# A change to a kernel

A Trainium2 kernel in raw Bass. Each change is traced through the code before it is run; then its result is given, and at the end why.

## The inputs

The reference program's inputs, by name, type and shape:

~~~text
L0_attn_X: float32 [2, 4096, 256]
L0_attn_W_in: float32 [1288, 256]
L0_attn_conv_w: float32 [768, 4]
L0_attn_conv_b: float32 [768]
L0_attn_dt_bias: float32 [8]
L0_attn_A_log: float32 [8]
L0_attn_D: float32 [8]
L0_attn_norm_w: float32 [512]
L0_attn_W_out: float32 [256, 512]
L0_ffn_gate_w: float32 [256, 64]
L0_ffn_shared_gate_w: float32 [256, 1]
L0_ffn_shared_gate_up_w: float32 [256, 1024]
L0_ffn_shared_down_w: float32 [512, 256]
L0_ffn_expert_gate_up_w: float32 [64, 256, 256]
L0_ffn_expert_down_w: float32 [64, 128, 256]
~~~

## The kernel

This version passes the check below. Parts that the changes do not touch are left out, as marked.

~~~python
import numpy as np
import concourse.bass as bass
from concourse import mybir
from concourse.alu_op_type import AluOpType as ALU
from contextlib import ExitStack
F32 = mybir.dt.float32
F32R = mybir.dt.float32r
BF16 = mybir.dt.bfloat16
U32 = mybir.dt.uint32
ACT = mybir.ActivationFunctionType
AX = mybir.AxisListType
P = 128
NB, LEN, DM = 2, 4096, 256
STEPS = LEN // P
TILES = NB * STEPS
TOK = NB * LEN
KD = DM // P
DI, NH, HD, NS = 512, 8, 64, 128
CONV = DI + 2 * NS
CT = CONV // P
TAPS = 4
HALO = TAPS - 1
KI = DI // P
ZA = DI // 2 - NH
EPS = 1e-5
NE, TOPK, CAP = 64, 8, 128
FI, FS = 128, 512
ROW = DM + NE
NEVER = -3.0e38
HALF = P // 2
BOUND, GRID, BURIED = 128.0, 12288.0, 32768.0
def is_number(j):
    return isinstance(j, int)
def plain(v):
    return v.bitcast(F32)
def follows(step):
    return not is_number(step) or step > 0
def build(nc, x_d, w_in_d, conv_w_d, conv_b_d, dt_bias_d, a_log_d, d_d, norm_w_d, w_out_d,
          gate_d, sgate_d, sgu_d, sdown_d, egu_d, edown_d, out_d):
    tokens_d = nc.dram_tensor("token_table", (TOK + CAP, ROW), F32, kind="Internal").ap()
    routed_d = nc.dram_tensor("routed_sum", (TOK + CAP, DM), F32, kind="Internal").ap()
    counts_d = nc.dram_tensor("count_table", ((TILES + 1) * NE, P), F32, kind="Internal").ap()
    xnt_d = nc.dram_tensor("normed_transposed", (STEPS, P, KD * NB * P), F32, kind="Internal").ap()
    ctx = ExitStack()
    with ctx:
        def sb(name, shape, dt=F32):
            return ctx.enter_context(nc.sbuf_tensor(name, shape, dt))
        phase = []
        def sem(name):
            if not phase:
                phase.append(ExitStack())
            phase.append(phase[0].enter_context(nc.semaphore(name)))
            return phase[-1]
        def end_phase():
            numbers = sorted(s.num for s in phase[1:])
            starts = [n for n in numbers if n - 1 not in numbers]
            with nc.Block() as block:
                @block.sync
                def _(eng):
                    for n in starts:
                        end = n
                        while end in numbers:
                            end += 1
                        eng.sem_clear(range(n, end))
            phase.pop(0).close()
            phase.clear()
        def sems(name, n=2):
            return [sem(f"{name}{k}") for k in range(n)]
        x_all = sb("x_all", [P, NB, STEPS, DM])
        counts = sb("counts", [P, STEPS * P])
        shared_tanh = sb("shared_tanh", [P, NB, STEPS])
        identity = sb("identity", [P, P])
        upto = sb("upto", [P, P])
        beyond = sb("beyond", [P, P])
        ones = sb("ones", [P, P])
        upto_bf = sb("upto_bf", [P, P], BF16)
        identity_bf = sb("identity_bf", [P, P], BF16)
        later_bf = sb("later_bf", [P, P], BF16)
        count_now = sb("count_now", [P, 1])
        minus_half = sb("minus_half", [P, NB])
        bank = [ctx.enter_context(nc.psum_tensor(f"bank{k}", [P, 512], F32)) for k in range(6)]
        bank_s = ctx.enter_context(nc.psum_tensor("bank_s", [P, 2, 512], F32))
        bank += [bank_s[:, k, :] for k in range(2)]
        memory = ExitStack()
        arena = [memory.enter_context(nc.sbuf_tensor("mamba_arena", [P, 21250], F32)), 0]
        def view(*shape):
            n = int(np.prod(shape))
            v = arena[0][:, arena[1]:arena[1] + n]
            arena[1] += n
            assert arena[1] <= arena[0].shape[1], arena[1]
            names = "abcd"[:len(shape)]
            if len(shape) > 1:
                v = v.rearrange(f"p ({' '.join(names)}) -> p {' '.join(names)}",
                                **{k: s for k, s in zip(names[1:], shape[1:])})
            return v
# ... lines 96 to 109 left out
        decay = view(NB, NH, P)
        cb_b = view(2, NB, P)
        cb, b_tok = cb_b[:, 0], cb_b[:, 1]
# ... lines 113 to 131 left out
        logit = view(NB, NE + 1)
# ... lines 133 to 139 left out
        chosen = memory.enter_context(nc.sbuf_tensor("chosen", [P, NB, NE], BF16))
        def part(name, *shape):
            return memory.enter_context(nc.sbuf_tensor(name, [P, *shape], F32R))
        E_IN = 2 * DI + 2 * NS + NH
        w_in_hi, w_in_lo = part("w_in_hi", KD, E_IN), part("w_in_lo", KD, E_IN)
        xnt_hi, xnt_lo = part("xnt_hi", KD, NB, HALO + P), part("xnt_lo", KD, NB, HALO + P)
        run_moving = part("run_moving", NH, P)
        run_fixed = part("run_fixed", NB, P)
        head_of = memory.enter_context(nc.sbuf_tensor("head_of", [P, NH], F32))
        run_parts = memory.enter_context(nc.sbuf_tensor("run_parts", [P, 2, NB, 2, 2 * NH], F32))
        a_all = memory.enter_context(nc.sbuf_tensor("a_all", [P, 6 * NH], F32))
# ... lines 151 to 153 left out
        zeros = memory.enter_context(nc.sbuf_tensor("zeros", [P, ROW], F32))
# ... lines 155 to 162 left out
        with nc.Block() as block:
            @block.gpsimd
            def _(pool):
                for m, v in ((identity, 0.0), (upto, 1.0), (beyond, 1.0), (ones, 1.0), (minus_half, -0.5)):
                    nc.gpsimd.memset(m[:, :], v).then_inc(s_mem, 1)
                pool.wait_ge(s_mem, 5)
                nc.gpsimd.affine_select(out=identity[:, :], in_=identity[:, :], compare_op=ALU.not_equal,
                                        fill=1.0, base=0, pattern=[[-1, P]], channel_multiplier=1).then_inc(s_sel, 1)
                nc.gpsimd.affine_select(out=upto[:, :], in_=upto[:, :], compare_op=ALU.is_ge,
                                        fill=0.0, base=0, pattern=[[1, P]], channel_multiplier=-1).then_inc(s_sel, 1)
                nc.gpsimd.affine_select(out=beyond[:, :], in_=beyond[:, :], compare_op=ALU.is_gt,
                                        fill=0.0, base=0, pattern=[[-1, P]], channel_multiplier=1).then_inc(s_sel, 1)
            @block.vector
            def _(dve):
                nc.vector.memset(zeros[:, :], 0.0)
                for half_of in (xnt_hi, xnt_lo):
                    nc.vector.memset(plain(half_of[:, :, :, 0:HALO]), 0.0)
                nc.vector.memset(state, 0.0)
                nc.vector.memset(count_now[:, :], 0.0)
                dve.wait_ge(s_sel, 3)
                nc.vector.tensor_copy(upto_bf[:, :], upto[:, :])
                nc.vector.tensor_copy(identity_bf[:, :], identity[:, :])
                nc.vector.tensor_scalar(later_bf[:, :], beyond[:, :], -BURIED, None, ALU.mult)
                nc.vector.tensor_reduce(head_of[:, :], identity[:, :].rearrange("p (m h) -> p h m", h=NH), AX.X,
                                        ALU.add).then_inc(s_head, 1)
                nc.vector.memset(plain(run_fixed[:, :, :]), 0.0).then_inc(s_head, 1)
                dve.wait_ge(s_head, 2)
                for b in range(NB):
                    nc.vector.tensor_copy(run_fixed[32 * b:32 * b + 32, b, :], ones[32 * b:32 * b + 32, :])
                nc.vector.tensor_scalar(run_moving[HALF:P, :, :], head_of[HALF:P, :].unsqueeze(2).broadcast_to([HALF, NH, P]),
                                        -1.0, None, ALU.mult)
                dve.wait_ge(s_wraw, 16 * 8)
                nc.vector.tensor_copy(w_gate[:, :, NE], w_sgate)
                for k in range(KI):
                    nc.vector.tensor_scalar(w_out[:, k, :], w_out[:, k, :], norm_w[:, k, :], None, ALU.mult)
                dve.wait_ge(s_high, 1)
                nc.vector.tensor_tensor(w_in_lo[:, :, :], w_in_raw, plain(w_in_hi[:, :, :]), ALU.subtract)
                dve.wait_ge(s_alog, 1)
                nc.vector.tensor_scalar(a_neg, a_neg, -1.0, None, ALU.mult).then_inc(s_prep, 1)
            @block.scalar
            def _(act):
                act.wait_ge(s_wraw, 16 * 8)
                nc.scalar.activation(a_neg, a_neg, ACT.Exp).then_inc(s_alog, 1)
                act.wait_ge(s_wload, 16 * 4)
                nc.scalar.activation(w_in_hi[:, :, :], w_in_raw, ACT.Copy).then_inc(s_high, 1)
            @block.sync
            def _(sp_):
                sp_.dma_start(w_out, w_out_d.rearrange("(k p) m -> p k m", p=P)).then_inc(s_wraw, 16)
                sp_.dma_start(norm_w, norm_w_d.rearrange("p (k one) -> p k one", one=1)).then_inc(s_wraw, 16)
                sp_.dma_start(conv_w, conv_w_d).then_inc(s_wraw, 16)
                sp_.dma_start(conv_b, conv_b_d.rearrange("p (c one) -> p c one", one=1)).then_inc(s_wraw, 16)
                for b in range(NB):
                    sp_.dma_start(a_neg[:, b, :], a_log_d.partition_broadcast(P)).then_inc(s_wraw, 16)
                    sp_.dma_start(dt_bias[:, b, :], dt_bias_d.partition_broadcast(P)).then_inc(s_wload, 16)
                sp_.dma_start(d_skip, d_d.partition_broadcast(P)).then_inc(s_wraw, 16)
                sp_.dma_start(w_in_raw, w_in_d.rearrange("(k p) e -> p k e", p=P)).then_inc(s_wload, 16)
                sp_.dma_start(w_gate[:, :, 0:NE], gate_d.rearrange("(k p) e -> p k e", p=P)).then_inc(s_wload, 16)
                sp_.dma_start(w_sgate, sgate_d).then_inc(s_wraw, 16)
        def of_step(t, j):
            if is_number(j):
                return t[:, :, j]
            if len(t.shape) == 3:
                return t[:, :, bass.ds(j, 1)].rearrange("p b o -> p (b o)")
            return t[:, :, bass.ds(j, 1), :].rearrange("p b o d -> p b (o d)")
# ... lines 227 to 254 left out
        run_high = sem("run_high")
        run_split = sem("run_split")
        run_turned = sem("run_turned")
        projected0, projected1, projected2, projected3, projected4, projected5 = sem("projected0"), sem("projected1"), sem("projected2"), sem("projected3"), sem("projected4"), sem("projected5")
        newest0, newest2 = sem("newest0"), sem("newest2")
        tap1_0, tap1_1, tap0_2, tap1_2 = sem("tap1_0"), sem("tap1_1"), sem("tap0_2"), sem("tap1_2")
        conv_ready0, conv_ready1, conv_ready2 = sem("conv_ready0"), sem("conv_ready1"), sem("conv_ready2")
        xc_ready = sem("xc_ready")
        bc_ready = sem("bc_ready")
        gate_ready1, gate_ready0 = sem("gate_ready1"), sem("gate_ready0")
        cb_done = sem("cb_done")
        cb_ready = sem("cb_ready")
        x_turned0, x_turned1 = sem("x_turned0"), sem("x_turned1")
        x_tok_ready0, x_tok_ready1 = sem("x_tok_ready0"), sem("x_tok_ready1")
        xdt_ready0 = sem("xdt_ready0")
        xw_ready0, xw_ready1 = sem("xw_ready0"), sem("xw_ready1")
        skip_ready0, skip_ready1 = sem("skip_ready0"), sem("skip_ready1")
        seg_done0, seg_done1 = sem("seg_done0"), sem("seg_done1")
        exp_ready0, exp_ready1 = sem("exp_ready0"), sem("exp_ready1")
        mix_ready0, mix_ready1 = sem("mix_ready0"), sem("mix_ready1")
        read_done0, read_done1 = sem("read_done0"), sem("read_done1")
        inter_ready0 = sem("inter_ready0")
        state_decayed0 = sem("state_decayed0")
        state_ready0, state_ready1 = sem("state_ready0"), sem("state_ready1")
        intra_done0, intra_done1 = sem("intra_done0"), sem("intra_done1")
# ... lines 280 to 307 left out
        top_found = sem("top_found")
        max_ready = sem("max_ready")
        rest_ready = sem("rest_ready")
        chosen_ready = sem("chosen_ready")
        expd_ready = sem("expd_ready")
        counts_done = sem("counts_done")
        counts_ready = sem("counts_ready")
        picked_ready = sem("picked_ready")
        top_sum_ready = sem("top_sum_ready")
        top_inverse = sem("top_inverse")
        weights_ready = sem("weights_ready")
        stored_weights = sem("stored_weights")
        DEPTH_1, AHEAD = 5, 3
        def real(j):
            return not is_number(j) or 0 <= j < STEPS
        def flat(v):
            return v.rearrange("p h d -> p (h d)")
        def per_head(v):
            return v.unsqueeze(2).broadcast_to([P, NH, HD])
        def pipeline(eng, iteration):
            for i in range(DEPTH_1 + 2):
                iteration(i)
            with eng.Fori(DEPTH_1 + 2, STEPS - AHEAD) as i:
                iteration(i)
            for i in range(STEPS - AHEAD, STEPS + DEPTH_1):
                iteration(i)
        with nc.Block() as block:
            @block.sync
            def _(eng):
                def load(j):
                    eng.dma_start(of_step(x_all, j),
                                  x_d[:, bass.ds(j * P, P), :].rearrange("b p d -> p b d")).then_inc(x_loaded, 16)
                for j in range(AHEAD):
                    load(j)
                    eng.wait_ge(x_loaded, 16 * (j + 1))
                rows = (TOK + CAP) // P
                eng.dma_start(routed_d.rearrange("(p a) d -> p a d", p=P),
                              zeros[:, 0:DM].unsqueeze(1).broadcast_to([P, rows, DM])).then_inc(tables_zeroed, 16)
                eng.dma_start(tokens_d[TOK:TOK + CAP, :], zeros[:, :]).then_inc(tables_zeroed, 16)
                def iteration(i):
                    j0, j3, j4 = i, i - 3, i - 4
                    if real(i + AHEAD):
                        load(i + AHEAD)
                        eng.wait_ge(x_loaded, 16 * i + (16 * AHEAD + 16))
                        eng.nop(nofuse=True)
                    if real(j4):
                        eng.wait_ge(x2t_ready, j4 + 1)
                        eng.nop(nofuse=True)
                        eng.dma_start(xnt_d[bass.ds(j4, 1), :, :].rearrange("o p f -> (o p) f"), x2t.rearrange("p k b t -> p (k b t)")).then_inc(stored_xnt, 16)
                    if real(j3):
                        eng.wait_ge(x2_normed, j3 + 1)
                        eng.nop(nofuse=True)
                        for b in range(NB):
                            eng.dma_start(tokens_d[bass.ds(j3 * P + b * LEN, P), 0:DM], x2_norm[:, b, :]).then_inc(stored_rows, 16)
                    if real(j4):
                        eng.wait_ge(weights_ready, j4 + 1)
                        eng.nop(nofuse=True)
                        for b in range(NB):
                            eng.dma_start(tokens_d[bass.ds(j4 * P + b * LEN, P), DM:ROW], weights[:, b, :]).then_inc(stored_weights, 16)
                pipeline(eng, iteration)
                eng.wait_ge(tables_zeroed, 32)
                eng.wait_ge(stored_rows, 32 * STEPS)
                eng.wait_ge(stored_xnt, 16 * STEPS)
                eng.wait_ge(stored_weights, 32 * STEPS)
            @block.tensor
            def _(eng):
                def transpose(out, in_):
                    return nc.tensor.transpose(out, in_, identity[:, :])
                def terms(x, w):
                    return [(n, k, x[i], w[j]) for n, (k, i, j) in
                            enumerate((k, i, j) for k in range(KD) for i, j in ((0, 0), (0, 1), (1, 0)))]
                xnt, w_in, LAST = (xnt_hi, xnt_lo), (w_in_hi, w_in_lo), 3 * KD - 1
                def iteration(i):
                    j0, j1, j2, j3, j4 = i, i - 1, i - 2, i - 3, i - 4
                    if real(j1):
                        if is_number(j1) and real(j1):
                            eng.wait_ge(cb_ready, j1 + 1)
                        eng.wait_ge(xw_ready0, j1 + 1)
                        if real(j1 - 4):
# ... lines 387 to 406 left out
                        eng.wait_ge(x_normed, j0 + 1)
                        for b in range(NB):
                            for k in range(KD):
                                last = transpose(bank[3][:, (k * NB + b) * P:(k * NB + b + 1) * P], x_norm[:, b, k * P:(k + 1) * P])
                        last.then_inc(xn_turned, 1)
                    if real(j1):
                        eng.wait_ge(mix_ready0, j1 + 1)
                        for h in range(NH):
                            last = nc.tensor.matmul(bank[5][:, h * HD:(h + 1) * HD], decay[:, 0, h, :], xdt[:, 0, h, :], start=True, stop=True)
                        last.then_inc(intra_done0, 1)
                    if real(j1):
                        for q in range(2):
                            nc.tensor.matmul(bank_s[:, q, :], run_fixed[:, 1, :], run_moving[:, 4 * q:4 * q + 4, :].rearrange("p h t -> p (h t)"),
                                             start=True, stop=False)
                            last = nc.tensor.matmul(bank_s[:, q, :], identity_bf[:, :], later_bf[:, :].unsqueeze(1).broadcast_to([P, 4, P]),
                                                    start=False, stop=True)
                        last.then_inc(seg_done1, 1)
                    if real(j0):
                        eng.wait_ge(xnt_ready, j0 + 1)
                        for n, k, x, w in terms(xnt, w_in):
                            last = nc.tensor.matmul(bank[2][:, 0:NB * (HALO + P)], w[:, k, DI + NH + 1 * P:DI + NH + 2 * P], x[:, k].rearrange("p b t -> p (b t)"),
                                                    start=n == 0, stop=n == LAST)
                        last.then_inc(projected1, 1)
                    if real(j0):
                        if real(j0 - 4):
                            eng.wait_ge(logit_ready, j0 - 3)
                        for n, k, x, w in terms(xnt, w_in):
                            last = nc.tensor.matmul(bank[4][:, 0:NB * (HALO + P)], w[:, k, DI + NH + 0 * P:DI + NH + 1 * P], x[:, k].rearrange("p b t -> p (b t)"),
# ... lines 435 to 448 left out
                    if real(j0):
                        if real(j0 - 1):
                            eng.wait_ge(mix_ready1, j0)
                        for n, k, x, w in terms(xnt, w_in):
                            last = nc.tensor.matmul(bank[6][:, 0:NB * (HALO + P)], w[:, k, DI + NH + 2 * P:DI + NH + 3 * P], x[:, k].rearrange("p b t -> p (b t)"),
# ... lines 454 to 475 left out
                    if real(j1):
                        if is_number(j1) and real(j1):
                            eng.wait_ge(mix_ready1, j1 + 1)
                        for h in range(NH):
                            last = nc.tensor.matmul(bank[2][:, h * HD:(h + 1) * HD], decay[:, 1, h, :], xdt[:, 1, h, :], start=True, stop=True)
# ... lines 481 to 541 left out
                            last = transpose(bank[2][:, c * P:(c + 1) * P], xbc[:, c, 1, :])
                        last.then_inc(x_turned1, 1)
                    if real(j0):
                        eng.wait_ge(bc_ready, j0 + 1)
                        for b in range(NB):
                            nc.tensor.matmul(bank[3][:, b * P:(b + 1) * P], xbc[:, 4, b, :], xbc[:, 5, b, :], start=True, stop=True)
                        for b in range(NB):
                            last = transpose(bank[3][:, (NB + b) * P:(NB + b + 1) * P], xbc[:, 4, b, :])
                        last.then_inc(cb_done, 1)
                    if real(j0):
                        eng.wait_ge(x_tok_ready0, j0 + 1)
                        for q in range(2):
                            nc.tensor.matmul(bank_s[:, q, :], run_fixed[:, 0, :], run_moving[:, 4 * q:4 * q + 4, :].rearrange("p h t -> p (h t)"),
                                             start=True, stop=False)
                            last = nc.tensor.matmul(bank_s[:, q, :], identity_bf[:, :], later_bf[:, :].unsqueeze(1).broadcast_to([P, 4, P]),
                                                    start=False, stop=True)
                        last.then_inc(seg_done0, 1)
                    if real(j0):
                        if real(j0 - 1):
                            eng.wait_ge(state_ready1, j0)
                        nc.tensor.matmul(bank[4][:, :], xbc[:, 5, 0, :], flat(state[:, 0]), start=True, stop=True).then_inc(read_done0, 1)
                    if real(j3):
                        if real(j3 + 3):
                            eng.wait_ge(cb_ready, j3 + 4)
                        for b in range(NB):
                            for k in range(KD):
                                last = transpose(bank[3][:, (k * NB + b) * P:(k * NB + b + 1) * P], x2_norm[:, b, k * P:(k + 1) * P])
                        last.then_inc(x2_turned, 1)
# ... lines 570 to 572 left out
                        nc.tensor.matmul(bank[5][:, :], xbc[:, 5, 1, :], flat(state[:, 1]), start=True, stop=True).then_inc(read_done1, 1)
                pipeline(eng, iteration)
            @block.scalar
            def _(eng):
                def copy(out, in_):
                    return nc.scalar.activation(out, in_, ACT.Copy)
                def normalise(out, x, shift, scale):
                    for b in range(NB):
                        last = nc.scalar.activation(out[:, b, :], x[b], ACT.Identity, bias=shift[:, b:b + 1], scale=scale[:, b:b + 1])
                    return last
                def iteration(i):
                    j0, j1, j2, j3, j4 = i, i - 1, i - 2, i - 3, i - 4
                    nc.scalar.preload_act_table_set("natural_log_exp_and_others")
                    if real(j1):
                        eng.wait_ge(seg_done0, j1 + 1)
                        both = bank_s[:, :, :].rearrange("p q f -> p (q f)")
                        nc.scalar.activation(both, both, ACT.Exp).then_inc(exp_ready0, 1)
                    if real(j4):
                        if real(j4 - 1):
                            eng.wait_ge(stored_xnt, 16 * j4)
                        eng.wait_ge(x2_turned, j4 + 1)
                        copy(x2t.rearrange("p k b t -> p (k b t)"), bank[3][:, :]).then_inc(x2t_ready, 1)
                    if real(j0):
                        eng.wait_ge(x_shift, j0 + 1)
                        x_now = of_step(x_all, j0)
                        normalise(x_norm, [x_now[:, b, :] for b in range(NB)], shift_x, rs_x).then_inc(x_normed, 1)
                    if real(j0):
                        eng.wait_ge(xn_turned, j0 + 1)
                        copy(xnt_hi[:, :, :, HALO:], bank[3][:, :].rearrange("p (k b t) -> p k b t", k=KD, b=NB)).then_inc(xnt_high_ready, 1)
                    if real(j3):
                        if real(j3 - 1):
# ... lines 604 to 607 left out
                    if real(j4):
                        if is_number(j4) and real(j4):
                            eng.wait_ge(logits_done, j4 + 1)
                        copy(logit.rearrange("p b e -> p (b e)"), bank[4][:, 0:NB * (NE + 1)]).then_inc(logit_ready, 1)
                    if real(j1):
                        eng.wait_ge(seg_done1, j1 + 1)
# ... lines 614 to 618 left out
                    if real(j0):
                        eng.wait_ge(projected0, j0 + 1)
                        nc.scalar.activation(half[:, 0], bank[4][:, 0:NB * (HALO + P)].rearrange("p (b t) -> p b t", b=NB)[:, :, HALO:], ACT.Identity, bias=conv_b[:, 0, :], scale=conv_w[:, 0, TAPS - 1:TAPS]).then_inc(newest0, 1)
                    if real(j1):
                        if is_number(j1) and real(j1):
# ... lines 624 to 636 left out
                    if real(j0):
                        eng.wait_ge(projected2, j0 + 1)
                        nc.scalar.activation(half[:, 2], bank[6][:, 0:NB * (HALO + P)].rearrange("p (b t) -> p b t", b=NB)[:, :, HALO:], ACT.Identity, bias=conv_b[:, 2, :], scale=conv_w[:, 2, TAPS - 1:TAPS]).then_inc(newest2, 1)
                    if real(j0):
                        eng.wait_ge(projected4, j0 + 1)
# ... lines 642 to 645 left out
                    if real(j1):
                        eng.wait_ge(y_turned0, j1 + 1)
                        copy(yt[:, 0].rearrange("p c t -> p (c t)"), bank[4][:, :]).then_inc(yt_ready0, 1)
                    if real(j2):
                        if is_number(j2) and real(j2):
                            eng.wait_ge(o_shift, j2 + 1)
                        normalise(o_norm, [bank[0][:, b * DM:(b + 1) * DM] for b in range(NB)], shift_o, rs_o).then_inc(o_applied, 1)
                    if real(j4):
                        eng.wait_ge(max_ready, j4 + 1)
                        for b in range(NB):
                            last = nc.scalar.activation(expd[:, b, :], logit[:, b, 0:NE], ACT.Exp, bias=neg_max[:, b:b + 1])
                        last.then_inc(expd_ready, 1)
                    if real(j0):
                        if is_number(j0) and real(j0 - 1):
                            eng.wait_ge(xw_ready1, j0)
                        eng.wait_ge(sums_done, j0 + 1)
                        nc.scalar.activation(decays.rearrange("p q b h -> p (q b h)"), bank[4][:, 4 * NH:10 * NH], ACT.Exp).then_inc(decays_ready, 1)
                    nc.scalar.preload_act_table_set("silu_and_others")
                    if real(j0):
                        eng.wait_ge(z_projected1, j0 + 1)
                        nc.scalar.activation(gate_z[:, 0, ZA:DI], bank[0][:, 0:DI - ZA], ACT.Silu).then_inc(gate_ready1, 1)
                    if real(j0):
                        eng.wait_ge(run_turned, j0 + 1)
                        for b in range(NB):
                            rows = slice(HALF + 32 * b, HALF + 32 * b + 32)
                            copy(run_fixed[rows, b, :], bank[2][rows, 0:P])
                        for h in range(NH):
                            last = nc.scalar.activation(run_moving[0:HALF, h, :], bank[2][0:HALF, 0:P], ACT.Copy, scale=head_of[0:HALF, h:h + 1])
                        last
                    if real(j0):
# ... lines 676 to 687 left out
                    if real(j0):
                        eng.wait_ge(x_turned0, j0 + 1)
                        copy(flat(x_tok[:, 0]), bank[7][:, :]).then_inc(x_tok_ready0, 1)
                    if real(j0):
                        eng.wait_ge(x_turned1, j0 + 1)
                        copy(flat(x_tok[:, 1]), bank[2][:, :]).then_inc(x_tok_ready1, 1)
                    if real(j0):
                        eng.wait_ge(cb_done, j0 + 1)
                        copy(cb_b.rearrange("p q b t -> p (q b t)"), bank[3][:, :]).then_inc(cb_ready, 1)
                    if real(j1):
                        if is_number(j1) and real(j1):
                            eng.wait_ge(y_turned1, j1 + 1)
                        copy(yt[:, 1].rearrange("p c t -> p (c t)"), bank[5][:, :]).then_inc(yt_ready1, 1)
                    if real(j1):
                        nc.scalar.activation(squares, flat(y[:, 1]), ACT.Square, accum_out=square_sum[:, 1:2]).then_inc(squares_ready1, 1)
                    if real(j4):
                        nc.scalar.activation(of_step(shared_tanh, j4), logit[:, :, NE], ACT.Tanh, scale=0.5)
                pipeline(eng, iteration)
            @block.vector
            def _(eng):
                def tt(out, a, b, op):
                    return nc.vector.tensor_tensor(out, a, b, op)
                def iteration(i):
                    j0, j1, j2, j3, j4, j5 = i, i - 1, i - 2, i - 3, i - 4, i - 5
                    if real(j0):
                        eng.wait_ge(x_loaded, 16 * j0 + 16)
                        x_now = of_step(x_all, j0)
                        for b in range(NB):
                            last = nc.vector.bn_stats(st_x[:, b, :], x_now[:, b, :])
                        last.then_inc(x_stats, 1)
                    if real(j0):
# ... lines 719 to 732 left out
                        eng.wait_ge(read_done0, j1 + 1)
                        tt(y[:, 0], bank[4][:, :].rearrange("p (h d) -> p h d", h=NH), per_head(decays[:, 0, 0, :]), ALU.mult).then_inc(inter_ready0, 1)
                    if real(j0):
                        eng.wait_ge(x_scale, j0 + 1)
                        nc.vector.scalar_tensor_tensor(shift_x, mv_x[:, :, 0], -1.0, rs_x, ALU.mult, ALU.mult).then_inc(x_shift, 1)
                    if real(j1):
                        if real(j1 - 1):
                            eng.wait_ge(squares_ready1, j1)
                        eng.wait_ge(read_done1, j1 + 1)
                        tt(y[:, 1], bank[5][:, :].rearrange("p (h d) -> p h d", h=NH), per_head(decays[:, 0, 1, :]), ALU.mult)
                    if real(j1):
                        eng.wait_ge(exp_ready0, j1 + 1)
                        tt(decay[:, 0], bank_s[:, :, :].rearrange("p q (h t) -> p (q h) t", t=P),
                           cb[:, 0, :].unsqueeze(1).broadcast_to([P, NH, P]), ALU.mult).then_inc(mix_ready0, 1)
                    if real(j2):
                        eng.wait_ge(out_done1, j2 + 1)
                        for b in range(NB):
                            last = nc.vector.bn_stats(st_o[:, b, :], bank[0][:, b * DM:(b + 1) * DM])
                        last.then_inc(o_stats, 1)
                    if real(j3):
                        eng.wait_ge(x2_scale, j3 + 1)
                        nc.vector.scalar_tensor_tensor(shift_2, mv_2[:, :, 0], -1.0, rs_2, ALU.mult, ALU.mult).then_inc(x2_shift, 1)
                    if real(j0):
                        eng.wait_ge(xnt_high_ready, j0 + 1)
                        tt(xnt_lo[:, :, :, HALO:], bank[3][:, :].rearrange("p (k b t) -> p k b t", k=KD, b=NB), plain(xnt_hi[:, :, :, HALO:]), ALU.subtract).then_inc(xnt_ready, 1)
                    if real(j2):
# ... lines 759 to 772 left out
                        last.then_inc(top_found, 1)
                    if real(j4):
                        eng.wait_ge(top_found, j4 + 1)
                        eng.nop(nofuse=True)
                        for b in range(NB):
                            last = nc.vector.match_replace(rest[:, b, :], top8[:, b, :], logit[:, b, 0:NE], NEVER)
                        last.then_inc(rest_ready, 1)
                    if real(j1):
                        eng.wait_ge(state_decayed0, j1 + 1)
                        tt(state[:, 0], bank[1][:, :].rearrange("p (h d) -> p h d", h=NH), state[:, 0], ALU.add).then_inc(state_ready0, 1)
                    if real(j1):
                        eng.wait_ge(exp_ready1, j1 + 1)
                        tt(decay[:, 1], bank_s[:, :, :].rearrange("p q (h t) -> p (q h) t", t=P),
                           cb[:, 1, :].unsqueeze(1).broadcast_to([P, NH, P]), ALU.mult).then_inc(mix_ready1, 1)
                    if real(j0):
                        eng.wait_ge(newest0, j0 + 1)
                        nc.vector.scalar_tensor_tensor(half[:, 0], bank[4][:, 0:NB * (HALO + P)].rearrange("p (b t) -> p b t", b=NB)[:, :, 0:0 + P], conv_w[:, 0, 0:1],
                                                       half[:, 0], ALU.mult, ALU.add)
                        nc.vector.scalar_tensor_tensor(half[:, 1], bank[2][:, 0:NB * (HALO + P)].rearrange("p (b t) -> p b t", b=NB)[:, :, 0:0 + P], conv_w[:, 1, 0:1],
                                                       half[:, 1], ALU.mult, ALU.add)
                    if real(j2):
                        eng.wait_ge(o_scale, j2 + 1)
                        nc.vector.scalar_tensor_tensor(shift_o, mv_o[:, :, 0], -1.0, rs_o, ALU.mult, ALU.mult).then_inc(o_shift, 1)
                    if real(j4):
                        eng.wait_ge(rest_ready, j4 + 1)
                        tt(chosen[:, :, :], rest, logit[:, :, 0:NE], ALU.not_equal).then_inc(chosen_ready, 1)
                    if real(j0):
                        eng.wait_ge(z_projected0, j0 + 1)
# ... lines 801 to 839 left out
                    if real(j0):
                        eng.wait_ge(a_ready, j0 + 1)
                        nc.vector.tensor_scalar(sp["a_grid"], sp["a"], -BOUND, GRID, ALU.max, ALU.add).then_inc(a_grid, 1)
                    if real(j0):
                        eng.wait_ge(a_grid, j0 + 1)
                        nc.vector.tensor_scalar(steps_a[:, :, 0, :], sp["a_grid"], -GRID, None, ALU.add).then_inc(a_high, 1)
                    if real(j0):
                        eng.wait_ge(a_high, j0 + 1)
                        nc.vector.scalar_tensor_tensor(steps_a[:, :, 1, :], sp["a"], -BOUND, steps_a[:, :, 0, :], ALU.max, ALU.subtract).then_inc(a_split, 1)
                    if real(j0):
                        eng.wait_ge(newest2, j0 + 1)
# ... lines 851 to 925 left out
            def _(eng):
                def tt(out, a, b, op):
                    return nc.gpsimd.tensor_tensor(out, a, b, op)
                def iteration(i):
# ... lines 930 to 996 left out
                        if is_number(j4) and real(j4):
                            eng.wait_ge(chosen_ready, j4 + 1)
                        eng.wait_ge(expd_ready, j4 + 1)
                        tt(picked, expd, chosen[:, :, :], ALU.mult).then_inc(picked_ready, 1)
                    if real(j4):
                        if real(j4 - 1):
                            eng.wait_ge(stored_weights, 32 * j4)
                        eng.wait_ge(top_inverse, j4 + 1)
                        tt(weights, picked, top_inv.unsqueeze(2).broadcast_to([P, NB, NE]), ALU.mult).then_inc(weights_ready, 1)
                    if real(j0):
                        eng.wait_ge(xdt_ready0, j0 + 1)
                        tt(xw[:, 0], xdt[:, 0], per_head(decays[:, 1, 0, :]), ALU.mult).then_inc(xw_ready0, 1)
                pipeline(eng, iteration)
        end_phase()
        memory.close()
        arena[:] = sb("experts_arena", [P, 18700]), 0
        shared = view(NB, STEPS // 2, DM)
        wsgu_raw = shared[:, 1, 0:KD * 2 * FS // DM, :].rearrange("p (k a) d -> p k (a d)", k=KD)
        wsdown_raw = shared[:, 1, KD * 2 * FS // DM:][:, 0:FS // P, :]
        ends = view(STEPS)
        ends_before = (shared[:, 0, 0:STEPS * P // (2 * DM), :].rearrange("p a d -> p (a d)").bitcast(BF16)
                       .rearrange("p (i j) -> p i j", j=P))
        carry_from = view(P)
        fold = view(NE // 2).bitcast(BF16)
        chunk_of = view(NE)
# ... lines 1022 to 1112 left out
        def real(j, steps):
            return not is_number(j) or 0 <= j < steps
        def pipeline(eng, iteration, first, last, end):
            for i in range(first):
                iteration(i)
            if last > first:
                with eng.Fori(first, last) as i:
                    iteration(i)
            for i in range(last, end):
                iteration(i)
        def tile_of(t, b, j):
            return t[:, b, j, :] if is_number(j) else t[:, b, bass.ds(j, 1), :].rearrange("p o d -> p (o d)")
        def tokens_of(d, g):
            return d.rearrange("(b l) d -> b l d", b=NB)[:, bass.ds(g * P, P), :].rearrange("b p d -> p b d")
        with nc.Block() as block:
            @block.sync
            def _(eng):
# ... lines 1130 to 1214 left out
                for stored in (out_stored0, out_stored1, out_stored2, out_stored3):
                    eng.wait_ge(stored, 16 * (STEPS // 4))
            @block.tensor
            def _(eng):
                def transpose(out, in_):
                    return nc.tensor.transpose(out, in_, identity[:, :])
                def up_shared(out, c, v):
                    for f in range(2):
                        columns = slice(f * FS + c * P, f * FS + (c + 1) * P)
                        parts = [(w, x, k) for k in range(KD) for w, x in ((wsgu_hi, xt_hi[v]), (wsgu_hi, xt_lo[v]), (wsgu_lo, xt_hi[v]))]
                        for n, (w, x, k) in enumerate(parts):
                            last = nc.tensor.matmul(out[:, f * 256:(f + 1) * 256], w[:, k, columns], x[:, k, :],
                                                    start=n == 0, stop=n == len(parts) - 1)
                    return last
                def down_shared(out, b, v):
                    for c in range(FS // P):
                        for n, (x, w) in enumerate(((act_hi[v], wsdown_hi), (act_hi[v], wsdown_lo), (act_lo[v], wsdown_hi))):
                            last = nc.tensor.matmul(out[:, b * DM:(b + 1) * DM], x[:, c, b * P:(b + 1) * P], w[:, c, :],
                                                    start=c + n == 0, stop=c == FS // P - 1 and n == 2)
                    return last
# ... lines 1235 to 1354 left out
            def _(eng):
                def copy(out, in_):
                    return nc.scalar.activation(out, in_, ACT.Copy)
                eng.dma_start(wsgu_raw, sgu_d.rearrange("(k p) f -> p k f", p=P)).then_inc(wsgu_loaded, 16)
# ... lines 1359 to 1368 left out
                def iteration_r1(i):
# ... lines 1370 to 1372 left out
                    if real(j1, 16):
                        eng.wait_ge(act_ready2, j1 + 1)
                        copy(act_hi[0][:, 2], act_s[:, 0, 2]).then_inc(act_high2, 1)
                    if real(j1, 16):
                        eng.wait_ge(act_ready3, j1 + 1)
                        copy(act_hi[0][:, 3], act_s[:, 0, 3]).then_inc(act_high3, 1)
                    if real(j1, 16):
                        eng.wait_ge(act_ready0, j1 + 1)
                        copy(act_hi[0][:, 0], act_s[:, 0, 0]).then_inc(act_high0, 1)
                    if real(j1, 16):
                        eng.wait_ge(up_e_done0, j1 + 1)
                        nc.scalar.activation(silu_e[:, 0], bank[1][:, :].rearrange("p (m f j) -> p m f j", m=2, f=2)[:, :, 0, :], ACT.Silu).then_inc(silu_e_ready0, 1)
                    if real(j0, 16):
                        eng.wait_ge(xt_loaded, 16 * j0 + 16)
                        copy(xt_hi[0][:, :, :], xt[:, 0]).then_inc(xt_high, 1)
                    if real(j1, 16):
                        eng.wait_ge(rows_turned1, j1 + 1)
# ... lines 1390 to 1426 left out
                    if real(j0, 16):
                        eng.wait_ge(act_ready1, j0 + 1)
                        copy(act_hi[0][:, 1], act_s[:, 0, 1]).then_inc(act_high1, 1)
                    if real(j0, 16):
                        if is_number(j0) and real(j0, 16):
                            eng.wait_ge(up_done3, j0 + 1)
                        nc.scalar.activation(silu_s[:, 0, 3], bank[3][:, 0:NB * P], ACT.Silu).then_inc(silu_ready3, 1)
                    if real(j0, 16):
                        eng.wait_ge(rows_turned0, j0 + 1)
                        copy(rows_t[:, 0].rearrange("p m k j -> p (m k j)"), bank[0][:, :]).then_inc(rows_t_ready0, 1)
                pipeline(eng, iteration_r1, 4, 16, 18)
                def iteration_r2(i):
                    j0, j1, j2 = i, i - 1, i - 2
                    if real(j1, 8):
                        eng.wait_ge(m_act_ready0, j1 + 1)
                        copy(act_hi[1][:, 0], act_s[:, 1, 0]).then_inc(m_act_high0, 1)
                    if real(j1, 8):
                        eng.wait_ge(m_act_ready3, j1 + 1)
                        copy(act_hi[1][:, 3], act_s[:, 1, 3]).then_inc(m_act_high3, 1)
                    if real(j2, 8):
                        eng.wait_ge(f_shift0, j2 + 1)
# ... lines 1448 to 1450 left out
                    if real(j0, 8):
                        eng.wait_ge(xt_loaded, 16 * j0 + 272)
                        copy(xt_hi[0][:, :, :], xt[:, 0]).then_inc(xt_high, 1)
                    if real(j0, 8):
                        eng.wait_ge(m_xt_loaded, 16 * j0 + 16)
                        copy(xt_hi[1][:, :, :], xt[:, 1]).then_inc(m_xt_high, 1)
                    if real(j2, 8):
                        eng.wait_ge(f_shift2, j2 + 1)
# ... lines 1459 to 1467 left out
                    if real(j0, 8):
                        eng.wait_ge(act_ready0, j0 + 17)
                        copy(act_hi[0][:, 0], act_s[:, 0, 0]).then_inc(act_high0, 1)
                    if real(j0, 8):
                        eng.wait_ge(act_ready2, j0 + 17)
                        copy(act_hi[0][:, 2], act_s[:, 0, 2]).then_inc(act_high2, 1)
                    if real(j0, 8):
                        eng.wait_ge(up_done1, j0 + 17)
# ... lines 1476 to 1484 left out
                    if real(j0, 8):
                        eng.wait_ge(act_ready3, j0 + 17)
                        copy(act_hi[0][:, 3], act_s[:, 0, 3]).then_inc(act_high3, 1)
                    if real(j0, 8):
                        eng.wait_ge(m_up_done2, j0 + 1)
                        nc.scalar.activation(silu_s[:, 1, 2], bank[2][:, 0:NB * P], ACT.Silu).then_inc(m_silu_ready2, 1)
                    if real(j0, 8):
                        copy(act_hi[0][:, 1], act_s[:, 0, 1]).then_inc(act_high1, 1)
                    if real(j0, 8):
                        eng.wait_ge(m_up_done1, j0 + 1)
                        nc.scalar.activation(silu_s[:, 1, 1], bank[4][:, 0:NB * P], ACT.Silu).then_inc(m_silu_ready1, 1)
                    if real(j0, 8):
                        eng.wait_ge(m_act_ready2, j0 + 1)
                        copy(act_hi[1][:, 2], act_s[:, 1, 2]).then_inc(m_act_high2, 1)
                    if real(j0, 8):
                        eng.wait_ge(m_up_done0, j0 + 1)
                        nc.scalar.activation(silu_s[:, 1, 0], bank[1][:, 0:NB * P], ACT.Silu).then_inc(m_silu_ready0, 1)
                    if real(j0, 8):
                        eng.wait_ge(m_act_ready1, j0 + 1)
                        copy(act_hi[1][:, 1], act_s[:, 1, 1]).then_inc(m_act_high1, 1)
                    if real(j0, 8):
                        eng.wait_ge(m_up_done3, j0 + 1)
# ... lines 1507 to 1514 left out
            def _(eng):
                nc.vector.memset(carry_from[:, 0:NE], 0.0)
                nc.vector.tensor_copy(carry_from[:, NE:P], identity[:, 0:NE]).then_inc(carry_matrix, 1)
                nc.vector.tensor_tensor(fold, identity[:, 0:NE], identity[:, NE:P], ALU.add)
                eng.wait_ge(carry_moved, 1)
# ... lines 1520 to 1540 left out
                def iteration_r1(i):
# ... lines 1542 to 1617 left out
                    if real(j1, 16):
                        nc.vector.tensor_scalar(gate_s[:, 0, :], of_step(shared_tanh, j1), 1.0, 0.5, ALU.add, ALU.mult).then_inc(gate_ready, 1)
                    if real(j0, 16):
                        eng.wait_ge(silu_ready1, j0 + 1)
# ... lines 1622 to 1626 left out
                def iteration_r2(i):
# ... lines 1628 to 1646 left out
                    if real(j1, 8):
                        nc.vector.tensor_scalar(gate_s[:, 0, :], of_step(shared_tanh, 2 * j1 + 16), 1.0, 0.5, ALU.add, ALU.mult).then_inc(gate_ready, 1)
                    if real(j1, 8):
                        eng.wait_ge(routed_loaded0, 16 * j1 + 16)
# ... lines 1651 to 1667 left out
                    if real(j1, 8):
                        nc.vector.tensor_scalar(gate_s[:, 1, :], of_step(shared_tanh, 2 * j1 + 17), 1.0, 0.5, ALU.add, ALU.mult).then_inc(m_gate_ready, 1)
                    if real(j0, 8):
                        eng.wait_ge(f_added1, j0 + 1)
# ... lines 1672 to 1891 left out
def kernel(**inputs):
# ... lines 1893 to 1895 left out
    def by_partition(v):
        return np.moveaxis(v.reshape(-1, P, *v.shape[1:]), 1, 0)
# ... lines 1898 to 1908 left out
    args = [nc.dram_tensor(k, v.shape, mybir.dt.from_np(v.dtype), kind="ExternalInput").ap() for k, v in laid.items()]
    out = nc.dram_tensor("out_0", (NB, LEN, DM), F32, kind="ExternalOutput").ap()
# ... lines 1911 to 1914 left out
~~~

## The check

Each version is built for the chip and then run in the instruction-level simulator with its race detector on. The run must end, and the outputs must be finite and agree with the reference within bounds. A version can fail by a data race, a semaphore race, a deadlock, NaN or inf, wrong values, a read of memory that it has not written, or a refusal by the build. The simulator fills memory that was never written with NaN and refuses most reads of bytes that still belong to an earlier tile.

## Change 1, to the kernel above

~~~diff
--- before.py
+++ after.py
@@ -28,7 +28,8 @@
 ROW = DM + NE
 NEVER = -3.0e38
 HALF = P // 2
-BOUND, GRID, BURIED = 128.0, 12288.0, 32768.0
+BOUND, GRID = 128.0, 12288.0
+DECAY_TOP = 2.0
 def is_number(j):
     return isinstance(j, int)
 def plain(v):
@@ -74,8 +75,6 @@
         beyond = sb("beyond", [P, P])
         ones = sb("ones", [P, P])
         upto_bf = sb("upto_bf", [P, P], BF16)
-        identity_bf = sb("identity_bf", [P, P], BF16)
-        later_bf = sb("later_bf", [P, P], BF16)
         count_now = sb("count_now", [P, 1])
         minus_half = sb("minus_half", [P, NB])
         bank = [ctx.enter_context(nc.psum_tensor(f"bank{k}", [P, 512], F32)) for k in range(6)]
@@ -181,8 +180,6 @@
                 nc.vector.memset(count_now[:, :], 0.0)
                 dve.wait_ge(s_sel, 3)
                 nc.vector.tensor_copy(upto_bf[:, :], upto[:, :])
-                nc.vector.tensor_copy(identity_bf[:, :], identity[:, :])
-                nc.vector.tensor_scalar(later_bf[:, :], beyond[:, :], -BURIED, None, ALU.mult)
                 nc.vector.tensor_reduce(head_of[:, :], identity[:, :].rearrange("p (m h) -> p h m", h=NH), AX.X,
                                         ALU.add).then_inc(s_head, 1)
                 nc.vector.memset(plain(run_fixed[:, :, :]), 0.0).then_inc(s_head, 1)
@@ -264,6 +261,7 @@
         gate_ready1, gate_ready0 = sem("gate_ready1"), sem("gate_ready0")
         cb_done = sem("cb_done")
         cb_ready = sem("cb_ready")
+        cb_masked = sem("cb_masked")
         x_turned0, x_turned1 = sem("x_turned0"), sem("x_turned1")
         x_tok_ready0, x_tok_ready1 = sem("x_tok_ready0"), sem("x_tok_ready1")
         xdt_ready0 = sem("xdt_ready0")
@@ -416,10 +414,8 @@
                         last.then_inc(intra_done0, 1)
                     if real(j1):
                         for q in range(2):
-                            nc.tensor.matmul(bank_s[:, q, :], run_fixed[:, 1, :], run_moving[:, 4 * q:4 * q + 4, :].rearrange("p h t -> p (h t)"),
-                                             start=True, stop=False)
-                            last = nc.tensor.matmul(bank_s[:, q, :], identity_bf[:, :], later_bf[:, :].unsqueeze(1).broadcast_to([P, 4, P]),
-                                                    start=False, stop=True)
+                            last = nc.tensor.matmul(bank_s[:, q, :], run_fixed[:, 1, :], run_moving[:, 4 * q:4 * q + 4, :].rearrange("p h t -> p (h t)"),
+                                                    start=True, stop=True)
                         last.then_inc(seg_done1, 1)
                     if real(j0):
                         eng.wait_ge(xnt_ready, j0 + 1)
@@ -551,10 +547,8 @@
                     if real(j0):
                         eng.wait_ge(x_tok_ready0, j0 + 1)
                         for q in range(2):
-                            nc.tensor.matmul(bank_s[:, q, :], run_fixed[:, 0, :], run_moving[:, 4 * q:4 * q + 4, :].rearrange("p h t -> p (h t)"),
-                                             start=True, stop=False)
-                            last = nc.tensor.matmul(bank_s[:, q, :], identity_bf[:, :], later_bf[:, :].unsqueeze(1).broadcast_to([P, 4, P]),
-                                                    start=False, stop=True)
+                            last = nc.tensor.matmul(bank_s[:, q, :], run_fixed[:, 0, :], run_moving[:, 4 * q:4 * q + 4, :].rearrange("p h t -> p (h t)"),
+                                                    start=True, stop=True)
                         last.then_inc(seg_done0, 1)
                     if real(j0):
                         if real(j0 - 1):
@@ -742,8 +736,9 @@
                         tt(y[:, 1], bank[5][:, :].rearrange("p (h d) -> p h d", h=NH), per_head(decays[:, 0, 1, :]), ALU.mult)
                     if real(j1):
                         eng.wait_ge(exp_ready0, j1 + 1)
-                        tt(decay[:, 0], bank_s[:, :, :].rearrange("p q (h t) -> p (q h) t", t=P),
-                           cb[:, 0, :].unsqueeze(1).broadcast_to([P, NH, P]), ALU.mult).then_inc(mix_ready0, 1)
+                        eng.wait_ge(cb_masked, j1 + 1)
+                        nc.vector.scalar_tensor_tensor(decay[:, 0], bank_s[:, :, :].rearrange("p q (h t) -> p (q h) t", t=P), DECAY_TOP,
+                                                       cb[:, 0, :].unsqueeze(1).broadcast_to([P, NH, P]), ALU.min, ALU.mult).then_inc(mix_ready0, 1)
                     if real(j2):
                         eng.wait_ge(out_done1, j2 + 1)
                         for b in range(NB):
@@ -782,8 +777,8 @@
                         tt(state[:, 0], bank[1][:, :].rearrange("p (h d) -> p h d", h=NH), state[:, 0], ALU.add).then_inc(state_ready0, 1)
                     if real(j1):
                         eng.wait_ge(exp_ready1, j1 + 1)
-                        tt(decay[:, 1], bank_s[:, :, :].rearrange("p q (h t) -> p (q h) t", t=P),
-                           cb[:, 1, :].unsqueeze(1).broadcast_to([P, NH, P]), ALU.mult).then_inc(mix_ready1, 1)
+                        nc.vector.scalar_tensor_tensor(decay[:, 1], bank_s[:, :, :].rearrange("p q (h t) -> p (q h) t", t=P), DECAY_TOP,
+                                                       cb[:, 1, :].unsqueeze(1).broadcast_to([P, NH, P]), ALU.min, ALU.mult).then_inc(mix_ready1, 1)
                     if real(j0):
                         eng.wait_ge(newest0, j0 + 1)
                         nc.vector.scalar_tensor_tensor(half[:, 0], bank[4][:, 0:NB * (HALO + P)].rearrange("p (b t) -> p b t", b=NB)[:, :, 0:0 + P], conv_w[:, 0, 0:1],
@@ -1006,6 +1001,9 @@
                     if real(j0):
                         eng.wait_ge(xdt_ready0, j0 + 1)
                         tt(xw[:, 0], xdt[:, 0], per_head(decays[:, 1, 0, :]), ALU.mult).then_inc(xw_ready0, 1)
+                    if real(j0):
+                        eng.wait_ge(cb_ready, j0 + 1)
+                        tt(cb, cb, upto[:, :].unsqueeze(1).broadcast_to([P, NB, P]), ALU.mult).then_inc(cb_masked, 1)
                 pipeline(eng, iteration)
         end_phase()
         memory.close()
~~~

### Trace

1. The diff, hunk by hunk.
 - Constants: `BURIED` goes and `DECAY_TOP = 2.0` comes.
 - Setup buffers: `identity_bf` and `later_bf` go, as do the two vector instructions that fill them.
 - Semaphores: `cb_masked` is added.
 - Tensor queue, `seg_done1` and `seg_done0` groups: the second matmul per half of `bank_s` goes, and the first becomes `start=True, stop=True`.
 - Vector queue, both mixes: `tt` becomes `scalar_tensor_tensor` with `min` then `mult`. The batch 0 mix also waits `cb_masked >= j1 + 1`.
 - Pool queue, end of the iteration: wait `cb_ready >= j0 + 1`, multiply `cb` in place by `upto`, increment `cb_masked`.

2. What did the removed matmul do? `later_bf` is `-32768 * beyond`, and `beyond[p, t]` is 1 where p > t. The matmul with the identity therefore added -32768 at every s > t, and `Exp` returned 0 there. The other matmul gives run[t] - run[s]: each batch's 32 low rows of `run_fixed` are ones against `run_moving` rows holding run[t] per head, and its 32 high rows hold run[s] against `-head_of`. Entries with s <= t are untouched by the removal, since 0 was added to them.

3. Does the new mask cover the same entries? `upto` starts as ones and keeps 1 where `-p + t >= 0`, filling 0 elsewhere. `cb` comes from `matmul(bank[3][...], xbc[:, 4, b, :], xbc[:, 5, b, :])`, so its partition is the index of group 4 and its free axis that of group 5. That is the same [s, t] layout in which `bank_s` multiplies it. At p=5, t=4 the mask is 0; at p=5, t=5 it is 1; at p=0, t=127 it is 1. The support agrees with `beyond` complemented.

4. Can unmasked exponentials spoil the product? For s > t the exponent is run[t] - run[s], which is nonnegative and may reach the sum of a whole tile's decay. Each step is clamped at `-BOUND` = -128, so the code bounds the sum only by about 127 * 128 = 16256, and fp32 `Exp` overflows near 88.7. An infinity can then be written to `bank_s`. The vector instruction takes `min(value, 2.0)` first, giving 2, and then 2 * 0 = 0. The order `ALU.min, ALU.mult` avoids inf * 0, so no NaN follows. For s <= t the exponential is at most 1 apart from rounding, so the bound 2 does not cut it. What remains is an intermediate infinity in PSUM if the inputs decay fast enough. The inputs are not printed, and the Trainium skill does not say how a simulator treats it; the check as stated demands finite outputs. This stays open as a risk.

5. Are the operands legal? The mix reads one tensor from PSUM (`bank_s`) and one from SBUF (`cb`), within the Trainium skill's PSUM rule of at most one PSUM tensor input for VectorE. The scalar is an immediate. `bank_s` flattens to [128, 8, 128], matching the broadcast `cb` and `decay[:, b]`. The pool instruction reads `cb` [P, 2, 128] and `upto` broadcast to the same shape, and writes `cb`. All are SBUF, so the ban on PSUM for GpSimd is not touched.

6. Who orders the pool's read after the scalar's write? `copy(cb_b...)` increments `cb_ready`, and the pool waits `j0 + 1`: 1 for tile 0, 17 for tile 16, 32 for tile 31. `cb_b` is fp32, and its second half `b_tok` is not written by the pool. In-place multiplication uses equal addresses element by element, so each partition stays with its own core. `upto` was finished in the setup block.

7. Does the vector engine read masked data? Batch 0 waits `cb_masked >= j1 + 1`. At i=1 that is 1, posted by the pool at i=0; at i=17 it is 17; at i=32 it is 32. Batch 1 has no such wait, but it stands later on the same vector queue, whose earlier wait covers the single pool instruction writing both batches. The Trainium skill describes VectorE as strict FIFO, so the later instruction cannot begin before that wait passed.

8. Can the scalar overwrite `cb` for tile j while tile j-1 is still being masked or read? Before its `bank[6]` matmuls the tensor queue waits `mix_ready1 >= j0`, and `cb_done` comes later on that queue. The scalar copy waits `cb_done >= j0 + 1`. Thus tile 1's copy follows `mix_ready1 = 1`, which follows `cb_masked = 1`. The same chain holds for tile 16 (value 16) and tile 31 (value 31). Both the pool write and the vector reads are closed.

9. Is there a cycle of waits? The pool instruction stands last in its iteration. It needs `cb_ready` of tile i, hence `cb_done`, hence `bc_ready` and the tensor work of iteration i. The next consumer, the vector mix at i+1, needs only this past increment. In the printed lines, nothing leading to `cb_ready` of tile i waits for pool work of iteration i+1. The `xw_ready0` increment precedes the new wait, so it is not delayed by it. The pool lines at 930 to 996 are left out, so later first waits there are unseen.

10. PSUM groups: a single matmul with `start=True, stop=True` clears and overwrites its 512-column bank; no later accumulation depends on it. `bank_s` reuse is still guarded: `mix_ready0` precedes the `seg_done1` matmuls on the tensor queue, and `mix_ready1` precedes the next `bank[6]` use. The scalar's in-place Exp still follows `seg_done0`, and the new vector instruction still waits `exp_ready0` or `exp_ready1`.

11. Removed names: every printed use of `identity_bf`, `later_bf` and `BURIED` is in the diff. Left-out lines cannot be checked. Dropping the two fills removes no increment, and `upto_bf` keeps its producer. `cb_masked` is counted only by the pool instruction, one per tile, so no foreign increment can meet its wait. It is created by `sem` and cleared with the rest by `end_phase`.

12. Weighing: masking, ordering, bank use and operands all close. The riskiest new access is the in-place pool write of `cb`, closed forward by `eng.wait_ge(cb_masked, j1 + 1)` and backward by `eng.wait_ge(mix_ready1, j0)`. The residual danger is an overflowing `Exp` being rejected before `min` limits it. A pass is expected, with an infinity on the way as the chief alternative.

Verdict before the run: it passes the check (chance of passing: 69 in 100).

### Result

The version produced NaN or inf.

~~~text
NonfiniteError: dt.float32@bank_s_set:[[1024, 128], [1, 1024]]_acted has 65017 nonfinite elements, 49.604034423828125%
~~~

## Trying a fix

Step 4 found it: the 65017 nonfinite elements of `bank_s` nearly match the 8 * 8128 = 65024 entries with s > t, where the in-place `Exp` overflows before `ALU.min`. The exponent itself must be bounded before both `Exp` instructions, without the second matmul.

~~~diff
--- before.py
+++ after.py
@@ -269,4 +269,5 @@
         skip_ready0, skip_ready1 = sem("skip_ready0"), sem("skip_ready1")
         seg_done0, seg_done1 = sem("seg_done0"), sem("seg_done1")
+        seg_clamped0, seg_clamped1 = sem("seg_clamped0"), sem("seg_clamped1")
         exp_ready0, exp_ready1 = sem("exp_ready0"), sem("exp_ready1")
         mix_ready0, mix_ready1 = sem("mix_ready0"), sem("mix_ready1")
@@ -579,5 +580,5 @@
                     nc.scalar.preload_act_table_set("natural_log_exp_and_others")
                     if real(j1):
-                        eng.wait_ge(seg_done0, j1 + 1)
+                        eng.wait_ge(seg_clamped0, j1 + 1)
                         both = bank_s[:, :, :].rearrange("p q f -> p (q f)")
                         nc.scalar.activation(both, both, ACT.Exp).then_inc(exp_ready0, 1)
@@ -605,5 +606,5 @@
                         copy(logit.rearrange("p b e -> p (b e)"), bank[4][:, 0:NB * (NE + 1)]).then_inc(logit_ready, 1)
                     if real(j1):
-                        eng.wait_ge(seg_done1, j1 + 1)
+                        eng.wait_ge(seg_clamped1, j1 + 1)
                         both = bank_s[:, :, :].rearrange("p q f -> p (q f)")
                         nc.scalar.activation(both, both, ACT.Exp).then_inc(exp_ready1, 1)
@@ -727,4 +728,7 @@
                         eng.wait_ge(read_done0, j1 + 1)
                         tt(y[:, 0], bank[4][:, :].rearrange("p (h d) -> p h d", h=NH), per_head(decays[:, 0, 0, :]), ALU.mult).then_inc(inter_ready0, 1)
+                    if real(j1):
+                        eng.wait_ge(seg_done0, j1 + 1)
+                        nc.vector.tensor_scalar(bank_s[:, :, :], bank_s[:, :, :], 0.0, None, ALU.min).then_inc(seg_clamped0, 1)
                     if real(j0):
                         eng.wait_ge(x_scale, j0 + 1)
@@ -751,4 +755,7 @@
                         eng.wait_ge(xnt_high_ready, j0 + 1)
                         tt(xnt_lo[:, :, :, HALO:], bank[3][:, :].rearrange("p (k b t) -> p k b t", k=KD, b=NB), plain(xnt_hi[:, :, :, HALO:]), ALU.subtract).then_inc(xnt_ready, 1)
+                    if real(j1):
+                        eng.wait_ge(seg_done1, j1 + 1)
+                        nc.vector.tensor_scalar(bank_s[:, :, :], bank_s[:, :, :], 0.0, None, ALU.min).then_inc(seg_clamped1, 1)
                     if real(j2):
                         eng.wait_ge(o_stats, j2 + 1)
~~~

With the exponent at most 0, `Exp` gives at most 1, and the masked `cb` still zeroes s > t. Each clamp follows its `seg_done` and precedes its `Exp`. The first stands before `x_shift`, the second after `xnt_ready`, so neither should close a cycle of waits. Risks are two more semaphores, the left-out second `Exp`, likely right behind the changed wait, and a race in the `cb` mask that the first fault hid. Chance of passing: 83 in 100.

The patched version passed the check.

The run confirms that bounding the exponent before both `Exp` instructions removes the fault; the patched version was not run on a chip. The patch cures the overflow and keeps the second matmul out. Its price is that each `Exp` now also waits for a vector pass over `bank_s`, and `DECAY_TOP` no longer limits anything. The second `Exp`, named above as a left-out risk, is printed in the context lines of the patch: it stands right behind `eng.wait_ge(seg_clamped1, j1 + 1)`.

## Why change 1 failed

The deciding rule comes from the check: a version fails by an infinity in an activation's own output, even one that a later instruction limits. Before the change the second matmul protected these lines: even 16256 - 32768 = -16512 gives exponential 0. On a chip, `ALU.min` with 2.0 before `ALU.mult` would turn infinity into 2, then 0, so likely only the checker objects (not run).

The trace in hindsight. Step 4 found the cause and weighed it wrongly, with "the check as stated demands finite outputs". The check also fails a version by NaN or inf as such, and that clause is not limited to outputs.

The step also left the size of the decays to unseen inputs. The printed code pointed at large ones: `-BOUND` allows 128 for one step, above the 88.7 that the step names, and the removed `BURIED` of 32768 exceeds the worst sum of 16256 that it computed. Step 12 then ranked the infinity as only an alternative.

The deciding steps 3, 6, 7 and 8 hold on recount, and the patched version keeps the mask and the waits on `cb_ready` and `cb_masked` that they traced. No second fault showed.

To carry over. When a mask moves from before an exponential to after it, bound the exponent at the entries no longer masked wherever it can overflow. Under a check that rejects infinities on the way, a later `min` does not excuse an overflow in the activation's own output.
